# Constant-readiness waits at the start of the vector and tensor streams of a fused state-space scan and top-2 mixture-of-experts layer

A Trainium2 kernel in raw Bass, reviewed for correctness before it was run.

## The reference

~~~python
import numpy as np
import jax
import jax.numpy as jnp
def _softmax(x, axis=-1):
    return jax.nn.softmax(x, axis=axis)
def _gelu(x):
    return jax.nn.gelu(x, approximate=True)
def _silu(x):
    return jax.nn.silu(x)
def _sigmoid(x):
    return jax.nn.sigmoid(x)
def _layernorm(x, axis=-1, eps=1e-05):
    m = jnp.mean(x, axis=axis, keepdims=True)
    v = jnp.var(x, axis=axis, keepdims=True)
    return (x - m) / jnp.sqrt(v + eps)
def _scatter_add(tgt, idx, src, axis=0):
    return tgt.at[idx].add(src)
def _segment_sum(src, seg, n):
    return jax.ops.segment_sum(src, seg, n)
kernel_name = 'mk_seq_preln_d1_jaxref_r8_66da82'
def setup_inputs(seed: int=0):
    np.random.seed(seed)
    _w = jnp.asarray
    def _L0_attn_setup():
        import jax, jax.numpy as jnp
        import numpy as np
        key = jax.random.key(seed)
        ks = jax.random.split(key, 6)
        Bsz, S, H, N = (4, 512, 128, 32)
        return {'x': jax.random.normal(ks[0], (Bsz, S, H), jnp.float32), 'A': jax.random.normal(ks[1], (N, N), jnp.float32) * 0.01, 'Bm': jax.random.normal(ks[2], (N, N), jnp.float32) * 0.01, 'C': jax.random.normal(ks[3], (H, N), jnp.float32) * 0.01, 'D': jnp.full((H,), 0.01, jnp.float32), 'W_in': jax.random.normal(ks[4], (N, H), jnp.float32) / np.sqrt(H).astype(np.float32), 'b_in': jnp.zeros((N,), jnp.float32)}
    _L0_attn_in = _L0_attn_setup()
    def _L0_ffn_setup():
        import jax, jax.numpy as jnp
        import numpy as np
        D_MODEL = 128
        NUM_EXPERTS = 8
        HIDDEN = 512
        TOP_K = 2
        key = jax.random.key(seed)
        ks = jax.random.split(key, 6)
        x = jax.random.normal(ks[0], (2, 128, D_MODEL), dtype=jnp.float32)
        gate_w = jax.random.normal(ks[1], (NUM_EXPERTS, D_MODEL), dtype=jnp.float32) * (1.0 / np.sqrt(D_MODEL))
        w1 = jax.random.normal(ks[2], (NUM_EXPERTS, HIDDEN, D_MODEL), dtype=jnp.float32) * (1.0 / np.sqrt(D_MODEL))
        b1 = jax.random.normal(ks[3], (NUM_EXPERTS, HIDDEN), dtype=jnp.float32) * 0.01
        w2 = jax.random.normal(ks[4], (NUM_EXPERTS, D_MODEL, HIDDEN), dtype=jnp.float32) * (1.0 / np.sqrt(HIDDEN))
        b2 = jax.random.normal(ks[5], (NUM_EXPERTS, D_MODEL), dtype=jnp.float32) * 0.01
        return {'x': x, 'gate_w': gate_w, 'w1': w1, 'b1': b1, 'w2': w2, 'b2': b2}
    _L0_ffn_in = _L0_ffn_setup()
    _d = {'L0_attn_x': _L0_attn_in['x'], 'L0_attn_A': _L0_attn_in['A'], 'L0_attn_Bm': _L0_attn_in['Bm'], 'L0_attn_C': _L0_attn_in['C'], 'L0_attn_D': _L0_attn_in['D'], 'L0_attn_W_in': _L0_attn_in['W_in'], 'L0_attn_b_in': _L0_attn_in['b_in'], 'L0_ffn_gate_w': _L0_ffn_in['gate_w'], 'L0_ffn_w1': _L0_ffn_in['w1'], 'L0_ffn_b1': _L0_ffn_in['b1'], 'L0_ffn_w2': _L0_ffn_in['w2'], 'L0_ffn_b2': _L0_ffn_in['b2']}
    _x0 = _d['L0_attn_x']
    _d['L0_attn_x'] = jax.random.normal(jax.random.fold_in(jax.random.key(seed), 1), (16, 256, 128), dtype=_x0.dtype)
    del _x0
    return _d
def reference(L0_attn_x, L0_attn_A, L0_attn_Bm, L0_attn_C, L0_attn_D, L0_attn_W_in, L0_attn_b_in, L0_ffn_gate_w, L0_ffn_w1, L0_ffn_b1, L0_ffn_w2, L0_ffn_b2):
    def _L0_attn_ref(x, A, Bm, C, D, W_in, b_in):
        import jax, jax.numpy as jnp
        import numpy as np
        u = jnp.einsum('bsh,nh->bsn', x, W_in) + b_in
        uB = jnp.einsum('bsn,mn->bsm', u, Bm)
        def step(h, uB_t):
            h = h @ A + uB_t
            return (h, h)
        h0 = jnp.zeros((x.shape[0], A.shape[0]), x.dtype)
        _, hs = jax.lax.scan(step, h0, jnp.swapaxes(uB, 0, 1))
        hs = jnp.swapaxes(hs, 0, 1)
        return jnp.einsum('bsn,hn->bsh', hs, C) + D
    def _L0_ffn_ref(x, gate_w, w1, b1, w2, b2):
        import jax, jax.numpy as jnp
        import numpy as np
        D_MODEL = 128
        NUM_EXPERTS = 8
        HIDDEN = 512
        TOP_K = 2
        B, S, D = x.shape
        xf = x.reshape(-1, D)
        T = xf.shape[0]
        gate_logits = xf @ gate_w.T
        gate_probs = jax.nn.softmax(gate_logits, axis=-1)
        topk_scores, topk_idx = jax.lax.top_k(gate_probs, TOP_K)
        topk_scores = topk_scores / jnp.sum(topk_scores, axis=-1, keepdims=True)
        combine = jnp.zeros((T, NUM_EXPERTS), dtype=x.dtype)
        combine = combine.at[jnp.arange(T)[:, None], topk_idx].set(topk_scores)
        h = jax.nn.relu(jnp.einsum('td,ehd->teh', xf, w1) + b1)
        expert_out = jnp.einsum('teh,edh->ted', h, w2) + b2
        out = jnp.einsum('ted,te->td', expert_out, combine)
        return out.reshape(B, S, D)
    x = L0_attn_x
    x = x + _L0_attn_ref(_layernorm(x, axis=-1), L0_attn_A, L0_attn_Bm, L0_attn_C, L0_attn_D, L0_attn_W_in, L0_attn_b_in)
    x = x + _L0_ffn_ref(_layernorm(x, axis=-1), L0_ffn_gate_w, L0_ffn_w1, L0_ffn_b1, L0_ffn_w2, L0_ffn_b2)
    return x
_drawn_inputs = setup_inputs
def setup_inputs(seed=0):
    import zlib
    import numpy as np
    out = dict(_drawn_inputs(seed))
    spreads = {'L0_attn_D': (0.009999999776482582, 0.6), 'L0_attn_b_in': (0.0, 0.8)}
    factors = {'L0_attn_A': 8.0,
     'L0_attn_Bm': 3.528,
     'L0_attn_C': 3.329,
     'L0_attn_W_in': 3.179,
     'L0_ffn_b1': 8.0,
     'L0_ffn_b2': 8.0}
    for name, (base, spread) in spreads.items():
        noise = np.random.default_rng([zlib.crc32(name.encode()), seed]).standard_normal(out[name].shape)
        drawn = base * np.exp(spread * noise) if base else spread * noise
        out[name] = jnp.asarray(drawn.astype(out[name].dtype))
    for name, factor in factors.items():
        out[name] = (out[name] * factor).astype(out[name].dtype)
    return out
~~~

## The kernel before

This version deadlocked:

~~~text
DeadlockException: Deadlock detected!
simulate(): machine quiescent with 18 timeline(s) still parked — deadlock:
  core 0 I-1062: parked on SemWait { wait: SyncWait { sync_type: semaphore, id: 106, ant_name: Some("s_pool"), wait_mode: sem_ge_imm, wait_value: Some(3), wait_reg: None }, receive_overhead_ns: 7 }
  core 0 I-1063: parked on DeviceAcquire { device: Engine { engine: DVE, component: WAIT_STAGE }, role: OTHER, parts: DeviceParts { mask: 65535, mode: 0 } }
  core 0 I-1064: parked on DeviceAcquire { device: Engine { engine: DVE, component: WAIT_STAGE }, role: OTHER, parts: DeviceParts { mask: 65535, mode: 0 } }
  core 0 I-1065: parked on DeviceAcquire { device: Engine { engine: DVE, component: WAIT_STAGE }, role: OTHER, parts: DeviceParts { mask: 65535, mode: 0 } }
  core 0 I-1067: parked on DeviceAcquire { device: Engine { engine: DVE, component: WAIT_STAGE }, role: OTHER, parts: DeviceParts { mask: 65535, mode: 0 } }
  core 0 I-1069: parked on DeviceAcquire { device: Engine { engine: DVE, component: WAIT_STAGE }, role: OTHER, parts: DeviceParts { mask: 65535, mode: 0 } }
  core 0 I-1070: parked on DeviceAcquire { device: Engine { engine: DVE, component: WAIT_STAGE }, role: OTHER, parts: DeviceParts { mask: 65535, mode: 0 } }
  core 0 I-1072: parked on DeviceAcquire { device: Engine { engine: DVE, component: WAIT_STAGE }, role: OTHER, parts: DeviceParts { mask: 65535, mode: 0 } }
[cut]
~~~

~~~python
import concourse.bass as bass
from concourse import mybir
from contextlib import ExitStack
FP32 = mybir.dt.float32
ALU = mybir.AluOpType
ACT = mybir.ActivationFunctionType
AX = mybir.AxisListType
P = 128
D = 128
N = 32
J = 4
TILES = 8
COLS = TILES * J
SEQ_CHUNKS = 64
SEQS = 2
G = 4
GT = TILES // G
DOUBLINGS = 6
E = 8
HID = 512
HC = HID // P
EPS = 1e-5
TOKENS = TILES * J * P
TOP = 2
B = 2 * P
UB = B // P
NB = (TOP * TOKENS + E * (B - 1)) // B
NU = NB * UB
ROW = D + E
WST = HID + HC * D + HC + 1
RING = 4
LOOPED = (NB - RING + 1) // RING * RING
HALF = TOKENS // 2
FP16 = mybir.dt.float16
BF16 = mybir.dt.bfloat16
I32 = mybir.dt.int32
def build(nc, x, A, AT, BmT, Bm, CT, Dv, W_in, b_in, gateT, wall, xg, out):
    ctx = ExitStack()
    with ctx:
        def sb(name, shape, dt=FP32):
            return ctx.enter_context(nc.sbuf_tensor(name, shape, dt))
        def sem(name):
            return ctx.enter_context(nc.semaphore(name))
        bank = [ctx.enter_context(nc.psum_tensor(f"bank{k}", [P, 512], FP32)) for k in range(8)]
        x_sb = sb("x_sb", [P, TILES, J, D])
        A_sb = sb("A_sb", [N, N])
        AT_sb = sb("AT_sb", [N, N])
        BmT_sb = sb("BmT_sb", [N, N])
        Bm_sb = sb("Bm_sb", [N, N])
        CT_sb = sb("CT_sb", [N, D])
        Win_sb = sb("Win_sb", [N, D])
        bin_sb = sb("bin_sb", [N, 1])
        Dbc = sb("Dbc", [P, D])
        gateT_sb = sb("gateT_sb", [D, E])
        w_sb = sb("w_sb", [P, E, WST])
        ident = sb("ident", [P, P])
        eiota = sb("eiota", [P, COLS, E])
        lower = sb("lower", [P, P], BF16)
        ones = sb("ones", [P, P], BF16)
        restart = sb("restart", [P, E, COLS])
        steps = sb("steps", [P, E, TOKENS // B])
        biota = sb("biota", [1, NB, E])
        riota = sb("riota", [P, P], FP16)
        uiota = sb("uiota", [P, NU], FP16)
        code = sb("code", [P, TOP * COLS])
        spare = sb("spare", [P, NB, UB])
        zrow = sb("zrow", [P, ROW])
        Apow = sb("Apow", [N, J + 1, N])
        ATpow = sb("ATpow", [N, J + 1, N])
        ATrep = sb("ATrep", [N, J + 1, G, N])
        sq = sb("sq", [N, DOUBLINGS, 2, N])
        sqrep = sb("sqrep", [N, DOUBLINGS, G, N])
        bd = sb("bd", [P, DOUBLINGS, P])
        Gst = sb("Gst", [D, (2 * J - 1) * N])
        Msum = sb("Msum", [N, J, N])
        v0 = sb("v0", [N, 1])
        BA = sb("BA", [N, P])
        hbias = sb("hbias", [P, 1])
        bdC = sb("bdC", [P, J, D])
        Rc = sb("Rc", [P, J, D])
        stats = sb("stats", [P, COLS, 6])
        mean = sb("mean", [P, COLS])
        var = sb("var", [P, COLS])
        sd = sb("sd", [P, COLS])
        rs = sb("rs", [P, COLS])
        tn = sb("tn", [P, COLS])
        xh = sb("xh", [P, TILES, J, ROW])
        xhT = sb("xhT", [D, TILES, J, P])
        hloc = sb("hloc", [P, TILES, P])
        ebuf = sb("ebuf", [P, GT * SEQS, SEQ_CHUNKS + 1])
        cbuf = sb("cbuf", [P, GT, P])
        lg = sb("lg", [P, COLS, E])
        ex = sb("ex", [P, COLS, E])
        pr = sb("pr", [P, COLS, E])
        oh = sb("oh", [P, TOP, COLS, E])
        both = sb("both", [P, COLS, E], BF16)
        r1 = sb("r1", [P, 6, COLS])
        tot = sb("tot", [P, E, COLS])
        upto = sb("upto", [P, E, COLS])
        cmp_ = sb("cmp_", [P, E, TOKENS // B])
        nblk = sb("nblk", [P, E])
        cum = sb("cum", [P, E])
        first = sb("first", [P, E])
        bcmp = sb("bcmp", [1, NB, E])
        bexp = sb("bexp", [1, NB])
        bexp_i = sb("bexp_i", [1, NB], I32)
        slot = sb("slot", [P, TOP * COLS])
        slot_i = sb("slot_i", [P, 3, TOP * COLS], I32)
        s_in = sb("s_in", [P, 2, TOP * COLS])
        R = sb("R", [P, TOP * COLS, P], FP16)
        O = sb("O", [P, TOP * COLS, NU], FP16)
        dc = sb("dc", [P, 2, NU])
        idx = sb("idx", [P, NU], I32)
        xr = sb("xr", [P, RING, UB, ROW])
        xgT = sb("xgT", [D, 2, B])
        wst = sb("wst", [P, 2, WST])
        hsb = sb("hsb", [P, HC, B])
        yT = sb("yT", [D, B])
        ys = sb("ys", [P, 2, UB, D])
        s_small = sem("s_small")
        s_x = [sem(f"s_x{i}") for i in range(2)]
        s_w = sem("s_w")
        s_const = sem("s_const")
        s_id = sem("s_id")
        s_pool = sem("s_pool")
        s_pe = sem("s_pe")
        s_v = sem("s_v")
        s_a = sem("s_a")
        s_set = sem("s_set")
        s_st = sem("s_st")
        s_var = sem("s_var")
        s_sd = sem("s_sd")
        s_xh = sem("s_xh")
        s_T = sem("s_T")
        s_xhT = sem("s_xhT")
        s_H = sem("s_H")
        s_hloc = sem("s_hloc")
        s_e = sem("s_e")
        s_sc = sem("s_sc")
        s_car = sem("s_car")
        s_y = sem("s_y")
        s_x2 = sem("s_x2")
        s_xd = sem("s_xd")
        s_T2 = sem("s_T2")
        s_xhT2 = sem("s_xhT2")
        s_g = sem("s_g")
        s_exp = sem("s_exp")
        s_lgm = sem("s_lgm")
        s_zero = sem("s_zero")
        s_both = sem("s_both")
        s_rank = sem("s_rank")
        s_share = sem("s_share")
        s_res = sem("s_res")
        s_rows = sem("s_rows")
        s_RO = sem("s_RO")
        s_idx = sem("s_idx")
        s_be = sem("s_be")
        s_dec = sem("s_dec")
        s_gat = [sem(f"s_gat{k}") for k in range(RING)]
        s_tx = sem("s_tx")
        s_xgT = sem("s_xgT")
        s_wst = sem("s_wst")
        s_up = sem("s_up")
        s_h = sem("s_h")
        s_dn = sem("s_dn")
        s_yT = sem("s_yT")
        s_ot = sem("s_ot")
        s_ys = sem("s_ys")
        s_sca = [sem(f"s_sca{k}") for k in range(2)]
        block = ctx.enter_context(nc.Block())
        x_v = x.rearrange("(i q j) d -> i q (j d)", q=P, j=J)
        out_v = out[0:TOKENS, :].rearrange("(i q j) d -> i q (j d)", q=P, j=J)
        xg_v = xg[0:TOKENS, :].rearrange("(i q j) w -> i q j w", q=P, j=J)
        CONSTS = 3 + 6 + 2 * TOP + 2
        SMALL = 9 + G
        def scattered(k, turn=0):
            return 16 * UB * (turn * (RING // 2) + k // 2 + 2)
        @block.sync
        def _(sp):
            for h in range(2):
                sp.dma_start(x_sb[:, 4 * h:4 * h + 4, :, :].rearrange("q i j d -> q i (j d)"),
                             x_v[4 * h:4 * h + 4].rearrange("i q n -> q i n")).then_inc(s_x[h], 16)
            sp.dma_start(w_sb[:, :, :], wall).then_inc(s_w, 16)
            with sp.Fori(0, TILES) as i:
                sp.wait_ge(s_x2, i + 1)
                sp.dma_start(out_v[bass.ds(i, 1)].rearrange("a q n -> q (a n)"),
                             x_sb[:, bass.ds(i, 1), :, :].rearrange("q a j d -> q (a j d)")).then_inc(s_res, 16)
            with sp.Fori(0, TILES) as i:
                sp.wait_ge(s_xh, TILES + i + 1)
                sp.dma_start(xg_v[bass.ds(i, 1), :, :, 0:D].rearrange("a q j d -> q (a j) d"),
                             xh[:, bass.ds(i, 1), :, 0:D].rearrange("q a j d -> q (a j) d")).then_inc(s_rows, 16)
            sp.wait_ge(s_share, 1)
            for i in range(TILES):
                sp.dma_start(xg_v[i, :, :, D:ROW], xh[:, i, :, D:ROW]).then_inc(s_rows, 16)
        @block.gpsimd
        def _(pool):
            nc.gpsimd.memset(ident[:], 0.0).then_inc(s_id, 1)
            nc.gpsimd.memset(bdC[:], 0.0).then_inc(s_id, 1)
            pool.wait_ge(s_id, 2)
            nc.gpsimd.affine_select(out=ident[:], in_=ident[:], compare_op=ALU.not_equal, fill=1.0, base=0,
                                    pattern=[[-1, P]], channel_multiplier=1).then_inc(s_pool, 1)
            nc.gpsimd.memset(zrow[:], 0.0).then_inc(s_zero, 1)
            pool.wait_ge(s_zero, 1)
            for u in range(UB):
                past = TOKENS + P * u
                nc.gpsimd.dma_start(out[past:past + P, :], zrow[:, 0:D]).then_inc(s_sca[0], 16)
                nc.gpsimd.dma_start(xg[past:past + P, :], zrow[:, :]).then_inc(s_sca[1], 16)
            nc.gpsimd.memset(ones[:], 1.0).then_inc(s_const, 1)
            nc.gpsimd.memset(lower[:], 1.0).then_inc(s_const, 1)
            nc.gpsimd.memset(restart[:], 1.0).then_inc(s_const, 1)
            def count(dst, pattern, base=0, q=0):
                nc.gpsimd.iota(dst, pattern, base=base, channel_multiplier=q,
                               allow_small_or_imprecise_dtypes=True).then_inc(s_const, 1)
            count(eiota[:], [[0, COLS], [-1, E]], base=E)
            count(steps[:], [[0, E], [B, TOKENS // B]])
            count(biota[:], [[1, NB], [0, E]])
            count(riota[:], [[1, P]])
            count(uiota[:], [[1, NU]])
            for m in range(2 * TOP):
                count(code[:, m * COLS // 2:(m + 1) * COLS // 2], [[J * P, TILES // 2], [1, J]],
                      base=1 if m % 2 else -HALF, q=J)
            count(spare[:], [[0, NB], [P, UB]], base=TOKENS - HALF, q=1)
            pool.wait_ge(s_const, 3)
            nc.gpsimd.affine_select(out=lower[:], in_=lower[:], compare_op=ALU.is_gt, fill=0.0, base=0,
                                    pattern=[[1, P]], channel_multiplier=-1).then_inc(s_const, 1)
            nc.gpsimd.affine_select(out=restart[:], in_=restart[:], compare_op=ALU.not_equal, fill=0.0, base=0,
                                    pattern=[[0, E], [1, COLS]], channel_multiplier=0).then_inc(s_const, 1)
            pool.wait_ge(s_small, 16 * SMALL)
            with pool.Fori(0, TILES) as i:
                for h in range(2):
                    pool.wait_ge(s_x[h], 16)
                pool.wait_ge(s_xh, i + 1)
                nc.gpsimd.tensor_tensor(x_sb[:, i, :, :], x_sb[:, i, :, :],
                                        Dbc[:, :].unsqueeze(1).to_broadcast([P, J, D]), ALU.add).then_inc(s_xd, 1)
            def gather(b):
                if b >= RING:
                    pool.wait_ge(s_ys, b - RING + 1)
                for u in range(UB):
                    nc.gpsimd.indirect_dma_start(
                        out=xr[:, b % RING, u, :], out_offset=None, in_=xg,
                        in_offset=bass.IndirectOffsetOnAxis(ap=idx[:, UB * b + u:UB * b + u + 1], axis=0),
                    ).then_inc(s_gat[b % RING], 16)
            def scatter(b):
                pool.wait_ge(s_ys, b + 1)
                pool.wait_ge(s_sca[(b + 1) % 2], scattered(b - 1))
                for u in range(UB):
                    nc.gpsimd.indirect_dma_start(
                        out=out, in_=ys[:, b % 2, u, :], in_offset=None, compute_op=ALU.add,
                        out_offset=bass.IndirectOffsetOnAxis(ap=idx[:, UB * b + u:UB * b + u + 1], axis=0),
                    ).then_inc(s_sca[b % 2], 16)
            pool.wait_ge(s_dec, 1)
            pool.wait_ge(s_rows, 16 * 2 * TILES)
            pool.wait_ge(s_sca[1], 16 * UB)
            for b in range(RING - 1):
                gather(b)
            pool.wait_ge(s_res, 16 * TILES)
            for b in range(NB):
                if b + RING - 1 < NB:
                    gather(b + RING - 1)
                scatter(b)
            for b in (NB - 2, NB - 1):
                pool.wait_ge(s_sca[b % 2], scattered(b))
        @block.scalar
        def _(act):
            for dst, src in ((A_sb, A), (AT_sb, AT), (BmT_sb, BmT), (Bm_sb, Bm), (CT_sb, CT), (Win_sb, W_in),
                             (bin_sb, b_in), (gateT_sb, gateT)):
                act.dma_start(dst[:, :], src).then_inc(s_small, 16)
            act.dma_start(Dbc[:, :], Dv.rearrange("(a d) -> a d", a=1).to_broadcast([P, D])).then_inc(s_small, 16)
            act.wait_ge(s_id, 2)
            for g in range(G):
                act.dma_start(bdC[N * g:N * g + N, g, :], CT).then_inc(s_small, 16)
            def root(layer):
                act.wait_ge(s_var, layer + 1)
                nc.scalar.activation(sd[:, :], var[:, :], ACT.Sqrt).then_inc(s_sd, 1)
            root(0)
            with act.Fori(0, TILES) as i:
                act.wait_ge(s_T, i + 1)
                nc.scalar.activation(xhT[:, i, :, :], bank[0][:, :], ACT.Identity).then_inc(s_xhT, 1)
                act.wait_ge(s_H, i + 1)
                nc.scalar.activation(hloc[:, i, :], bank[1][:, 0:P], ACT.Identity,
                                     bias=hbias[:, :]).then_inc(s_hloc, 1)
            root(1)
            with act.Fori(0, TILES) as i:
                act.wait_ge(s_T2, i + 1)
                nc.scalar.activation(xhT[:, i, :, :], bank[0][:, :], ACT.Identity).then_inc(s_xhT2, 1)
            act.wait_ge(s_lgm, 1)
            nc.scalar.activation(ex[:, :, :], lg[:, :, :], ACT.Exp).then_inc(s_exp, 1)
            def stage(b, k):
                e = nc.scalar.value_load(bexp_i[0:1, bass.ds(b, 1)], min_val=0, max_val=E - 1)
                nc.scalar.activation(wst[:, k % 2, :], w_sb[:, bass.ds(e, 1), :].rearrange("p a n -> p (a n)"),
                                     ACT.Identity).then_inc(s_wst, 1)
            def hidden(b, k):
                for c in range(HC):
                    act.wait_ge(s_up, HC * b + c + 1)
                    nc.scalar.activation(hsb[:, c, :], bank[c][:, 0:B], ACT.Relu,
                                         bias=wst[:, k % 2, WST - 1 - HC + c:WST - HC + c]).then_inc(s_h, 1)
            act.wait_ge(s_w, 16)
            act.wait_ge(s_be, 1)
            stage(0, 0)
            stage(1, 1)
            act.wait_ge(s_wst, 2)
            hidden(0, 0)
            with act.Fori(0, LOOPED // RING) as turn:
                for k in range(RING):
                    b = RING * turn + k
                    hidden(b + 1, k + 1)
                    stage(b + 2, k)
                    act.wait_ge(s_wst, b + 3)
            for b in range(LOOPED, NB):
                if b + 1 < NB:
                    hidden(b + 1, b + 1)
                if b + 2 < NB:
                    stage(b + 2, b)
                    act.wait_ge(s_wst, b + 3)
        @block.vector
        def _(dve):
            chain = [0]
            def link(ins):
                chain[0] += 1
                ins.then_inc(s_v, 1)
                dve.wait_ge(s_v, chain[0])
            nc.vector.memset(Gst[:], 0.0)
            nc.vector.memset(bd[:], 0.0)
            link(nc.vector.memset(ebuf[:], 0.0))
            dve.wait_ge(s_small, 16 * SMALL)
            dve.wait_ge(s_pool, 3)
            nc.vector.tensor_copy(Apow[:, 0, :], ident[0:N, 0:N])
            nc.vector.tensor_copy(ATpow[:, 0, :], ident[0:N, 0:N])
            nc.vector.tensor_copy(Apow[:, 1, :], A_sb[:, :])
            nc.vector.tensor_copy(ATpow[:, 1, :], AT_sb[:, :]).then_inc(s_set, 1)
            S = bank[7]
            dve.wait_ge(s_pe, 1)
            nc.vector.tensor_copy(v0[:, :], bank[5][0:N, 0:1])
            for k in range(2, J + 1):
                dve.wait_ge(s_pe, k)
                nc.vector.tensor_copy(Apow[:, k, :], S[0:N, 0:N])
                nc.vector.tensor_copy(ATpow[:, k, :], S[0:N, N:2 * N]).then_inc(s_set, 1)
            link(nc.vector.tensor_copy(sq[:, 0, :, :].rearrange("n a m -> n (a m)"), S[0:N, 0:2 * N]))
            for k in range(J + 1):
                nc.vector.tensor_copy(ATrep[:, k, :, :], ATpow[:, k, :].unsqueeze(1).to_broadcast([N, G, N]))
            nc.vector.tensor_copy(Msum[:, 0, :], Apow[:, 0, :])
            link(nc.vector.tensor_tensor(Msum[:, 1, :], Apow[:, 0, :], Apow[:, 1, :], ALU.add))
            link(nc.vector.tensor_tensor(Msum[:, 2, :], Msum[:, 1, :], Apow[:, 2, :], ALU.add))
            nc.vector.tensor_tensor(Msum[:, 3, :], Msum[:, 2, :], Apow[:, 3, :], ALU.add).then_inc(s_set, 1)
            for k in range(DOUBLINGS):
                nc.vector.tensor_copy(sqrep[:, k, :, :],
                                      sq[:, k, 1, :].unsqueeze(1).to_broadcast([N, G, N])).then_inc(s_set, 1)
                dve.wait_ge(s_pe, J + 1 + k)
                if k < DOUBLINGS - 1:
                    nc.vector.tensor_copy(sq[:, k + 1, :, :].rearrange("n a m -> n (a m)"), S[0:N, 0:2 * N])
                for g in range(G):
                    last = nc.vector.tensor_copy(bd[N * g:N * g + N, k, N * g:N * g + N],
                                                 S[N * g:N * g + N, 2 * N:3 * N])
                if k < DOUBLINGS - 1:
                    link(last)
                else:
                    last.then_inc(s_set, 1)
            dve.wait_ge(s_pe, J + 1 + DOUBLINGS)
            nc.vector.tensor_copy(BA[:, :], S[0:N, 0:P]).then_inc(s_set, 1)
            dve.wait_ge(s_pe, J + 2 + DOUBLINGS)
            nc.vector.tensor_copy(Gst[:, (J - 1) * N:(2 * J - 1) * N], S[:, 0:J * N])
            nc.vector.tensor_copy(hbias[:, :], S[:, J * N:J * N + 1]).then_inc(s_set, 1)
            dve.wait_ge(s_pe, J + 3 + DOUBLINGS)
            nc.vector.tensor_copy(Rc[:, :, :].rearrange("n j d -> n (j d)"), bank[6][:, :]).then_inc(s_set, 1)
            def statistics(i, src):
                for j in range(J):
                    last = nc.vector.bn_stats(stats[:, bass.ds(J * i + j, 1), :].rearrange("p a s -> p (a s)"),
                                              src[:, i, j, :])
                last.then_inc(s_st, 1)
            def moments(layer):
                dve.wait_ge(s_st, TILES * (layer + 1))
                nc.vector.tensor_tensor(mean[:, :], stats[:, :, 1], stats[:, :, 4], ALU.add)
                nc.vector.tensor_tensor(tn[:, :], stats[:, :, 1], stats[:, :, 4], ALU.subtract)
                link(nc.vector.tensor_tensor(var[:, :], stats[:, :, 2], stats[:, :, 5], ALU.add))
                nc.vector.tensor_scalar(mean[:, :], mean[:, :], 0.5, None, ALU.mult)
                link(nc.vector.tensor_tensor(tn[:, :], tn[:, :], tn[:, :], ALU.mult))
                link(nc.vector.tensor_scalar(tn[:, :], tn[:, :], 0.25, EPS, ALU.mult, ALU.add))
                nc.vector.scalar_tensor_tensor(var[:, :], var[:, :], 1.0 / D, tn[:, :],
                                               ALU.mult, ALU.add).then_inc(s_var, 1)
                dve.wait_ge(s_sd, layer + 1)
                link(nc.vector.reciprocal(rs[:, :], sd[:, :]))
                link(nc.vector.tensor_tensor(tn[:, :], rs[:, :], rs[:, :], ALU.mult))
                link(nc.vector.tensor_tensor(tn[:, :], tn[:, :], var[:, :], ALU.mult))
                link(nc.vector.tensor_scalar(tn[:, :], tn[:, :], -0.5, 1.5, ALU.mult, ALU.add))
                link(nc.vector.tensor_tensor(rs[:, :], rs[:, :], tn[:, :], ALU.mult))
            def normalise(i, src):
                for j in range(J):
                    last = nc.vector.tensor_scalar(xh[:, i, j, 0:D], src[:, i, j, :],
                                                   mean[:, bass.ds(J * i + j, 1)], rs[:, bass.ds(J * i + j, 1)],
                                                   ALU.subtract, ALU.mult)
                last.then_inc(s_xh, 1)
            for h in range(2):
                dve.wait_ge(s_x[h], 16)
            with dve.Fori(0, TILES) as i:
                statistics(i, x_sb)
            moments(0)
            with dve.Fori(0, TILES) as i:
                normalise(i, x_sb)
            dve.wait_ge(s_hloc, TILES)
            for g in range(G):
                last = nc.vector.tensor_copy(
                    ebuf[N * g:N * g + N, :, 1:],
                    hloc[P - N:P, GT * g:GT * g + GT, :].rearrange("n t (s c) -> n (t s) c", s=SEQS))
            last.then_inc(s_e, 1)
            for k in range(DOUBLINGS):
                step = 1 << k
                dve.wait_ge(s_sc, k + 1)
                dve.wait_ge(s_e, k + 1)
                nc.vector.tensor_tensor(
                    ebuf[:, :, 1 + step:], ebuf[:, :, 1 + step:],
                    bank[2][:, 0:GT * P].rearrange("n (s c) -> n s c", c=SEQ_CHUNKS)[:, :, 0:SEQ_CHUNKS - step],
                    ALU.add).then_inc(s_e, 1)
            dve.wait_ge(s_e, DOUBLINGS + 1)
            nc.vector.tensor_copy(cbuf[:, :, :].rearrange("n t (s c) -> n (t s) c", s=SEQS),
                                  ebuf[:, :, 0:SEQ_CHUNKS]).then_inc(s_car, 1)
            dve.wait_ge(s_xd, TILES)
            for i in range(TILES):
                dve.wait_ge(s_y, i + 1)
                x_tile = x_sb[:, i, :, :].rearrange("q j d -> q (j d)")
                nc.vector.tensor_tensor(x_tile, x_tile, bank[i % 2][:, :], ALU.add).then_inc(s_x2, 1)
                dve.wait_ge(s_x2, i + 1)
                statistics(i, x_sb)
            moments(1)
            with dve.Fori(0, TILES) as i:
                normalise(i, x_sb)
            dve.wait_ge(s_const, CONSTS)
            dve.wait_ge(s_g, 1)
            def wide(a, n=E):
                return a.unsqueeze(2).to_broadcast([P, a.shape[1], n])
            G3 = bank[5][:, 0:COLS * E].rearrange("p (t e) -> p t e", e=E)
            link(nc.vector.tensor_reduce(r1[:, 0, :], G3, AX.X, ALU.max))
            nc.vector.tensor_tensor(lg[:, :, :], G3, wide(r1[:, 0, :]), ALU.subtract).then_inc(s_lgm, 1)
            dve.wait_ge(s_lgm, 1)
            link(nc.vector.scalar_tensor_tensor(pr[:, :, :], lg[:, :, :], 0.0, eiota[:, :, :],
                                                ALU.is_equal, ALU.mult))
            link(nc.vector.tensor_reduce(r1[:, 1, :], pr[:, :, :], AX.X, ALU.max))
            link(nc.vector.tensor_tensor(oh[:, 0, :, :], eiota[:, :, :], wide(r1[:, 1, :]), ALU.is_equal))
            link(nc.vector.scalar_tensor_tensor(pr[:, :, :], oh[:, 0, :, :], -3e38, lg[:, :, :], ALU.mult, ALU.add))
            link(nc.vector.tensor_reduce(r1[:, 2, :], pr[:, :, :], AX.X, ALU.max))
            link(nc.vector.tensor_tensor(pr[:, :, :], pr[:, :, :], wide(r1[:, 2, :]), ALU.is_equal))
            link(nc.vector.tensor_tensor(pr[:, :, :], pr[:, :, :], eiota[:, :, :], ALU.mult))
            link(nc.vector.tensor_reduce(r1[:, 3, :], pr[:, :, :], AX.X, ALU.max))
            link(nc.vector.tensor_tensor(oh[:, 1, :, :], eiota[:, :, :], wide(r1[:, 3, :]), ALU.is_equal))
            nc.vector.tensor_tensor(both[:, :, :], oh[:, 0, :, :], oh[:, 1, :, :], ALU.add).then_inc(s_both, 1)
            dve.wait_ge(s_exp, 1)
            link(nc.vector.tensor_reduce(r1[:, 4, :], ex[:, :, :], AX.X, ALU.add))
            link(nc.vector.reciprocal(r1[:, 4, :], r1[:, 4, :]))
            dve.wait_ge(s_both, 1)
            link(nc.vector.tensor_tensor(pr[:, :, :], ex[:, :, :], wide(r1[:, 4, :]), ALU.mult))
            link(nc.vector.tensor_tensor(pr[:, :, :], pr[:, :, :], both[:, :, :], ALU.mult))
            link(nc.vector.tensor_reduce(r1[:, 4, :], pr[:, :, :], AX.X, ALU.add))
            link(nc.vector.reciprocal(r1[:, 4, :], r1[:, 4, :]))
            nc.vector.tensor_tensor(xh[:, :, :, D:ROW].rearrange("q i j e -> q (i j) e"), pr[:, :, :],
                                    wide(r1[:, 4, :]), ALU.mult).then_inc(s_share, 1)
            dve.wait_ge(s_rank, 1)
            link(nc.vector.tensor_copy(tot[:, :, :], bank[7][:, 0:COLS * E].rearrange("p (t e) -> p e t", e=E)))
            link(nc.vector.tensor_tensor_scan(upto[:, :, :].rearrange("p e t -> p (e t)"),
                                              restart[:, :, :].rearrange("p e t -> p (e t)"),
                                              tot[:, :, :].rearrange("p e t -> p (e t)"), 0.0, ALU.mult, ALU.add))
            nc.vector.tensor_tensor(tot[:, :, :], upto[:, :, :], tot[:, :, :], ALU.subtract)
            link(nc.vector.tensor_tensor(cmp_[:, :, :], wide(upto[:, :, COLS - 1], TOKENS // B), steps[:, :, :],
                                         ALU.is_gt))
            link(nc.vector.tensor_reduce(nblk[:, :], cmp_[:, :, :], AX.X, ALU.add))
            link(nc.vector.tensor_tensor_scan(cum[:, :], ones[:, 0:E], nblk[:, :], 0.0, ALU.mult, ALU.add))
            link(nc.vector.tensor_tensor(first[:, :], cum[:, :], nblk[:, :], ALU.subtract))
            nc.vector.tensor_tensor(bcmp[:, :, :], biota[:, :, :], cum[0:1, :].unsqueeze(1).to_broadcast([1, NB, E]),
                                    ALU.is_ge)
            link(nc.vector.scalar_tensor_tensor(tot[:, :, :], wide(first[:, :], COLS), float(B), tot[:, :, :],
                                                ALU.mult, ALU.add))
            link(nc.vector.tensor_reduce(bexp[:, :], bcmp[:, :, :], AX.X, ALU.add))
            nc.vector.tensor_scalar(bexp_i[:, :], bexp[:, :], float(E - 1), None, ALU.min).then_inc(s_be, 1)
            link(nc.vector.tensor_tensor(lg[:, :, :], bank[6][:, 0:COLS * E].rearrange("p (t e) -> p t e", e=E),
                                         tot[:, :, :].rearrange("p e t -> p t e"), ALU.add))
            for k in range(TOP):
                link(nc.vector.tensor_tensor(oh[:, k, :, :], oh[:, k, :, :], lg[:, :, :], ALU.mult))
            link(nc.vector.tensor_reduce(slot[:, :], oh[:, :, :, :].rearrange("p k t e -> p (k t) e"), AX.X, ALU.add))
            link(nc.vector.tensor_copy(slot_i[:, 0, :], slot[:, :]))
            nc.vector.tensor_scalar(slot_i[:, 1, :], slot_i[:, 0, :], P - 1, None, ALU.bitwise_and)
            link(nc.vector.tensor_scalar(slot_i[:, 2, :], slot_i[:, 0, :], P.bit_length() - 1, None,
                                         ALU.logical_shift_right))
            link(nc.vector.tensor_copy(s_in[:, :, :], slot_i[:, 1:3, :]))
            with dve.Fori(0, TOP * COLS // 8) as t:
                for m in range(8):
                    n = 8 * t + m
                    nc.vector.tensor_scalar(R[:, bass.ds(n, 1), :].rearrange("p a r -> p (a r)"), riota[:, :],
                                            s_in[:, 0, bass.ds(n, 1)], None, ALU.is_equal)
                    last = nc.vector.tensor_scalar(O[:, bass.ds(n, 1), :].rearrange("p a u -> p (a u)"), uiota[:, :],
                                                   s_in[:, 1, bass.ds(n, 1)], code[:, bass.ds(n, 1)],
                                                   ALU.is_equal, ALU.mult)
                last.then_inc(s_RO, 1)
            dve.wait_ge(s_idx, 1)
            a = bank[4][:, 0:NU]
            nc.vector.scalar_tensor_tensor(dc[:, 1, :], a, 0.0, spare[:, :, :].rearrange("p b u -> p (b u)"),
                                           ALU.is_equal, ALU.mult)
            link(nc.vector.tensor_scalar(dc[:, 0, :], a, 0.0, -1.0, ALU.is_gt, ALU.mult))
            link(nc.vector.scalar_tensor_tensor(dc[:, 0, :], a, float(HALF), dc[:, 0, :], ALU.add, ALU.add))
            nc.vector.tensor_tensor(idx[:, :], dc[:, 0, :], dc[:, 1, :], ALU.add).then_inc(s_dec, 1)
            def rows_in(b, k):
                dve.wait_ge(s_tx, b + 1)
                nc.vector.tensor_copy(xgT[:, k % 2, :], bank[6][:, 0:B]).then_inc(s_xgT, 1)
            def rows_out(turn, k):
                b = RING * turn + k
                dve.wait_ge(s_dn, b + 1)
                nc.vector.tensor_scalar(yT[:, :], bank[4][:, 0:B], wst[:, k % 2, WST - 1:WST], None,
                                        ALU.add).then_inc(s_yT, 1)
                e = nc.vector.value_load(bexp_i[0:1, bass.ds(b, 1)], min_val=0, max_val=E - 1)
                dve.wait_ge(s_ot, b + 1)
                dve.wait_ge(s_sca[k % 2], scattered(k - 2, turn))
                for u in range(UB):
                    last = nc.vector.tensor_scalar(ys[:, k % 2, u, :], bank[5][:, u * P:u * P + P],
                                                   xr[:, k, u, bass.ds(e + D, 1)], None, ALU.mult)
                last.then_inc(s_ys, 1)
            dve.wait_ge(s_wst, 2)
            rows_in(0, 0)
            rows_in(1, 1)
            with dve.Fori(0, LOOPED // RING) as turn:
                for k in range(RING):
                    b = RING * turn + k
                    rows_out(turn, k)
                    rows_in(b + 2, k)
            for b in range(LOOPED, NB):
                turn, k = b // RING, b % RING
                rows_out(turn, k)
                if b + 2 < NB:
                    rows_in(b + 2, k)
        @block.tensor
        def _(pe):
            S = bank[7]
            mm = nc.tensor.matmul
            pe.wait_ge(s_small, 16 * SMALL)
            pe.wait_ge(s_pool, 3)
            pe.wait_ge(s_set, 1)
            mm(bank[5][0:N, 0:1], BmT_sb[:, :], bin_sb[:, :], start=True, stop=True).then_inc(s_pe, 1)
            for k in range(2, J + 1):
                pe.wait_ge(s_set, k - 1)
                mm(S[0:N, 0:N], AT_sb[:, :], Apow[:, k - 1, :], start=True, stop=True)
                mm(S[0:N, N:2 * N], A_sb[:, :], ATpow[:, k - 1, :], start=True, stop=True).then_inc(s_pe, 1)
            for k in range(DOUBLINGS):
                pe.wait_ge(s_set, J + 2 + k)
                mm(S[0:N, 0:N], sq[:, k, 1, :], sq[:, k, 0, :], start=True, stop=True)
                mm(S[0:N, N:2 * N], sq[:, k, 0, :], sq[:, k, 1, :], start=True, stop=True)
                mm(S[:, 2 * N:3 * N], sqrep[:, k, :, :].rearrange("n g m -> n (g m)"), ident[0:N, 0:N],
                   start=True, stop=True).then_inc(s_pe, 1)
            base = J + 1 + DOUBLINGS
            pe.wait_ge(s_set, base + 1)
            mm(S[0:N, 0:P], Bm_sb[:, :], Apow[:, 0:J, :].rearrange("n j m -> n (j m)"),
               start=True, stop=True).then_inc(s_pe, 1)
            pe.wait_ge(s_set, base + 2)
            mm(S[:, 0:P], Win_sb[:, :], BA[:, :], start=True, stop=True)
            mm(S[:, P:P + 1], Msum[:, :, :].rearrange("n j m -> n (j m)"), v0[:, :],
               start=True, stop=True).then_inc(s_pe, 1)
            for j in range(J):
                last = mm(bank[6][:, j * D:j * D + D], ATrep[:, j + 1, :, :].rearrange("n g m -> n (g m)"),
                          CT_sb[:, :], start=True, stop=True)
            last.then_inc(s_pe, 1)
            pe.wait_ge(s_set, base + 4)
            for i in range(TILES):
                pe.wait_ge(s_xh, i + 1)
                for j in range(J):
                    last = nc.tensor.transpose(bank[0][:, j * P:j * P + P], xh[:, i, j, 0:D], ident[:, :])
                last.then_inc(s_T, 1)
                pe.wait_ge(s_xhT, i + 1)
                for j in range(J):
                    last = mm(bank[1][:, 0:P], Gst[:, (J - 1 - j) * N:(2 * J - 1 - j) * N], xhT[:, i, j, :],
                              start=(j == 0), stop=(j == J - 1))
                last.then_inc(s_H, 1)
            for k in range(DOUBLINGS):
                pe.wait_ge(s_e, k + 1)
                mm(bank[2][:, 0:GT * P].rearrange("n (s c) -> n s c", c=SEQ_CHUNKS), bd[:, k, :], ebuf[:, :, 1:],
                   start=True, stop=True).then_inc(s_sc, 1)
            pe.wait_ge(s_car, 1)
            for i in range(TILES):
                g = i // GT
                if i >= 2:
                    pe.wait_ge(s_x2, i - 1)
                mm(bank[i % 2][:, :], hloc[:, i, :], bdC[:, :, :].rearrange("n j d -> n (j d)"),
                   start=True, stop=False)
                mm(bank[i % 2][:, :], cbuf[N * g:N * g + N, i % GT, :],
                   Rc[N * g:N * g + N, :, :].rearrange("n j d -> n (j d)"), start=False, stop=True).then_inc(s_y, 1)
            pe.wait_ge(s_x2, TILES)
            for i in range(TILES):
                pe.wait_ge(s_xh, TILES + i + 1)
                for j in range(J):
                    last = nc.tensor.transpose(bank[0][:, j * P:j * P + P], xh[:, i, j, 0:D], ident[:, :])
                last.then_inc(s_T2, 1)
                pe.wait_ge(s_xhT2, i + 1)
                for j in range(J):
                    c = (J * i + j) * E
                    last = mm(bank[5][:, c:c + E], xhT[:, i, j, :], gateT_sb[:, :], start=True, stop=True)
            last.then_inc(s_g, 1)
            pe.wait_ge(s_const, CONSTS)
            pe.wait_ge(s_both, 1)
            mm(bank[6][:, 0:COLS * E], lower[:, :], both[:, :, :].rearrange("p t e -> p (t e)"), start=True, stop=True)
            mm(bank[7][:, 0:COLS * E], ones[:, :], both[:, :, :].rearrange("p t e -> p (t e)"),
               start=True, stop=True).then_inc(s_rank, 1)
            for n in range(TOP * COLS):
                if n % 8 == 0:
                    pe.wait_ge(s_RO, n // 8 + 1)
                last = mm(bank[4][:, 0:NU], R[:, n, :], O[:, n, :], start=(n == 0), stop=(n == TOP * COLS - 1))
            last.then_inc(s_idx, 1)
            def rows_in(turn, k):
                pe.wait_ge(s_gat[k], 16 * UB * (turn + 1))
                for u in range(UB):
                    last = nc.tensor.transpose(bank[6][:, u * P:u * P + P], xr[:, k, u, 0:D], ident[:, :])
                last.then_inc(s_tx, 1)
            def up(b, k):
                pe.wait_ge(s_wst, b + 1)
                pe.wait_ge(s_xgT, b + 1)
                for c in range(HC):
                    mm(bank[c][:, 0:B], wst[:, k % 2, c * P:c * P + P], xgT[:, k % 2, :],
                       start=True, stop=True).then_inc(s_up, 1)
            def down(b, k):
                for c in range(HC):
                    pe.wait_ge(s_h, HC * b + c + 1)
                    last = mm(bank[4][:, 0:B], wst[:, k % 2, HID + c * D:HID + c * D + D], hsb[:, c, :],
                              start=(c == 0), stop=(c == HC - 1))
                last.then_inc(s_dn, 1)
            def rows_out(b):
                pe.wait_ge(s_yT, b + 1)
                for u in range(UB):
                    last = nc.tensor.transpose(bank[5][:, u * P:u * P + P], yT[:, u * P:u * P + P], ident[:, :])
                last.then_inc(s_ot, 1)
            rows_in(0, 0)
            pe.wait_ge(s_xgT, 1)
            rows_in(0, 1)
            up(0, 0)
            down(0, 0)
            with pe.Fori(0, LOOPED // RING) as turn:
                for k in range(RING):
                    b = RING * turn + k
                    up(b + 1, k + 1)
                    rows_out(b)
                    rows_in(turn + (k + 2) // RING, (k + 2) % RING)
                    down(b + 1, k + 1)
            for b in range(LOOPED, NB):
                if b + 1 < NB:
                    up(b + 1, b + 1)
                rows_out(b)
                if b + 2 < NB:
                    rows_in((b + 2) // RING, (b + 2) % RING)
                if b + 1 < NB:
                    down(b + 1, b + 1)
def kernel(L0_attn_x, L0_attn_A, L0_attn_Bm, L0_attn_C, L0_attn_D, L0_attn_W_in, L0_attn_b_in,
           L0_ffn_gate_w, L0_ffn_w1, L0_ffn_b1, L0_ffn_w2, L0_ffn_b2):
    import numpy as np
    import concourse.bacc as bacc
    from concourse.bass_utils import run_bass_kernel_spmd
    a = [np.asarray(v) for v in (L0_attn_x, L0_attn_A, L0_attn_Bm, L0_attn_C, L0_attn_D, L0_attn_W_in, L0_attn_b_in,
                                 L0_ffn_gate_w, L0_ffn_w1, L0_ffn_b1, L0_ffn_w2, L0_ffn_b2)]
    x, A, Bm, C, Dv, W_in, b_in, gate_w, w1, b1, w2, b2 = a
    laid = {
        "x": x.reshape(TILES * J * P, D), "A": A, "AT": A.T, "BmT": Bm.T, "Bm": Bm, "CT": C.T, "Dv": Dv,
        "W_in": W_in, "b_in": b_in.reshape(N, 1), "gateT": gate_w.T,
        "wall": np.concatenate([w1.transpose(2, 0, 1),
                                w2.transpose(0, 2, 1).reshape(E, HC, P, D).transpose(2, 0, 1, 3).reshape(P, E, HC * D),
                                b1.reshape(E, HC, P).transpose(2, 0, 1), b2.T.reshape(D, E, 1)], axis=2),
    }
    laid = {k: np.ascontiguousarray(v) for k, v in laid.items()}
    nc = bacc.Bacc("TRN2", target_bir_lowering=False, num_devices=1)
    args = [nc.dram_tensor(k, v.shape, mybir.dt.float32, kind="ExternalInput").ap() for k, v in laid.items()]
    by = dict(zip(laid, args))
    out = nc.dram_tensor("out", (TOKENS + B, D), mybir.dt.float32, kind="ExternalOutput").ap()
    xg = nc.dram_tensor("xg", (TOKENS + B, ROW), mybir.dt.float32, kind="Internal").ap()
    build(nc, by["x"], by["A"], by["AT"], by["BmT"], by["Bm"], by["CT"], by["Dv"], by["W_in"], by["b_in"],
          by["gateT"], by["wall"], xg, out)
    r = run_bass_kernel_spmd(nc, [laid], core_ids=[0])
    return r.results[0]["out"][0:TOKENS].reshape(x.shape)
~~~

## The change

The kernel computes a pre-norm linear-recurrence layer followed by a pre-norm top-2-of-8 expert layer in one hand-synchronised program. Tokens are sorted into 39 blocks of 256 slots per expert, gathered, passed through double-buffered expert weights and scatter-added onto the residual. The revision makes the vector and tensor engines wait for `s_pool` to reach 1, which is the single increment posted when the identity matrix is ready. `ones`, `lower`, `restart` and the iotas are covered by `s_const`.

~~~diff
--- before.py
+++ after.py
@@ -322,9 +322,9 @@
             nc.vector.memset(Gst[:], 0.0)
             nc.vector.memset(bd[:], 0.0)
             link(nc.vector.memset(ebuf[:], 0.0))
             dve.wait_ge(s_small, 16 * SMALL)
-            dve.wait_ge(s_pool, 3)
+            dve.wait_ge(s_pool, 1)
             nc.vector.tensor_copy(Apow[:, 0, :], ident[0:N, 0:N])
             nc.vector.tensor_copy(ATpow[:, 0, :], ident[0:N, 0:N])
             nc.vector.tensor_copy(Apow[:, 1, :], A_sb[:, :])
             nc.vector.tensor_copy(ATpow[:, 1, :], AT_sb[:, :]).then_inc(s_set, 1)
@@ -527,9 +527,9 @@
         def _(pe):
             S = bank[7]
             mm = nc.tensor.matmul
             pe.wait_ge(s_small, 16 * SMALL)
-            pe.wait_ge(s_pool, 3)
+            pe.wait_ge(s_pool, 1)
             pe.wait_ge(s_set, 1)
             mm(bank[5][0:N, 0:1], BmT_sb[:, :], bin_sb[:, :], start=True, stop=True).then_inc(s_pe, 1)
             for k in range(2, J + 1):
                 pe.wait_ge(s_set, k - 1)
~~~

## The check

The check is the build for the chip, then a run in the instruction-level simulator with its race detector on. The run must end, and the outputs must be finite and agree with the reference within bounds. The ways it can end:

A. it passes
B. a data race: two accesses to the same memory (SBUF, PSUM or DRAM) that nothing orders, a PSUM bank conflict among them
C. a semaphore race: a wait that different increments can meet, or an increment or clear that is not ordered with a wait and can change what the wait sees
D. deadlock or hang: instructions wait on each other for ever, whether the build finds the cycle, the simulator stops, or the run times out
E. NaN or inf turns up in an output or on the way
F. wrong values: finite, but they differ from the reference by more than the check allows
G. a read of memory that was never written or still holds another tile's data, or an access out of bounds
H. the build refuses the kernel: no space, an operand or instruction that the hardware rules do not allow, or a check of the builder such as low-precision accumulation
I. the chip stops the program with an error

## The review, before the run

**The changed waits.** `s_pool` has one increment, on the `affine_select` that finishes `ident`. The value 1 is therefore reachable and sufficient for every reader of `ident`. `lower`, `restart` and the iotas post to `s_const`: 3 memsets, 10 iotas and 2 selects make 15, which equals `CONSTS`. Their DVE and PE readers wait for `CONSTS`.

**Setup counts.**
- `s_small` receives 8+1+4 = 13 loads, equal to `SMALL`.
- `s_set` reaches 4 after the powers, 5 after `Msum`, 6..11 with `sqrep`, 12 with the last `bd`, then 13, 14 and 15. PE waits for 6+k, 12, 13 and 15.
- `s_pe` reaches 4, then 5..10, then 11, 12 and 13, and matches the DVE waits.
- Bank 7 is rewritten only after DVE has copied it.

**Scan and norm.** `s_st` reaches 8 and 16, and `s_xh` 8 and 16. Banks 0 and 1 pass from ACT to the y matmuls through `s_hloc` and `s_car`. The GpSimd add to `x_sb` sits between `s_xh` and `s_xd`. The chunk algebra (`Gst`, `bd`, `Rc`) agrees with h = hA + uB.

**Routing.** NB = 10232//256 = 39 covers the worst case. Codes lie in [-2048, 2048] without 0 for real tokens, so they are exact in fp16. Empty slots decode to rows 4096..4351, which are zeroed in `out` and `xg`. Rows within one block are distinct, so the two scatters of a block do not overlap.

**DMA counts.** `s_rows` reaches 256 and `s_res` 128. `scattered(-2)` = `scattered(-1)` = 32, which are the zero fills. The zero fill of `out` reaches scatter 0 through the DVE wait on `s_sca[0]` and then `s_ys`. Each parity is waited at its full total before it grows.

**Expert loop buffers.**
- `xgT` and bank 6: PE `up(b+1)` waits for `s_xgT` ≥ b+2 before the transposes of b+2.
- Banks 0..3 and `hsb`: `down(b)` waits for all of `s_h`, and `up(b+1)` follows it.
- Bank 4 and `yT`: `rows_out(b)` waits for `s_yT` before `down(b+1)`.
- Bank 5, `xr` and `ys`: covered by `s_yT`, `s_ys` and `s_sca`.
- The loop covers blocks 0..35 and the tail 36..38 on ACT, DVE and PE. No wait cycle was found.

**Least trust: `wst`.** It has two slots. ACT's `stage(b + 2, k)` rewrites all 1029 columns of the slot that block b used, including column 1028, the output bias. That column is read by DVE in `rows_out`: `nc.vector.tensor_scalar(yT[:, :], bank[4][:, 0:B], wst[:, k % 2, WST - 1:WST], None,`.

Take b = 0.
- ACT runs `hidden(1, 1)`, whose last wait is `s_up` ≥ 8, and then `stage(2, 0)` into slot 0.
- PE order is `down(0, 0)`, `up(1, 1)`, `rows_out(0)`. `s_up` = 8 proves that `down(0)` finished reading the weights. It comes before PE's own `pe.wait_ge(s_yT, b + 1)`.
- `up(1, 1)` also waits for `s_xgT` ≥ 2. That is DVE's `rows_in(1, 1)`, issued before `rows_out(0, 0)`.
- DVE's bias read waits only for `s_dn` ≥ 1.

After `down(0)` there are two independent paths: DVE reading slot 0's bias, and PE `up(1)` leading to ACT overwriting that slot. ACT waits for neither `s_yT` nor `s_ys`. For general b, the newest DVE work known to `up(b+1)` is `rows_in(b+1)`, which follows `rows_out(b-1)` but precedes `rows_out(b)`. The write-after-read is therefore unordered for every b with a `stage(b+2)`.

In time the DVE read probably comes first, since four matmuls and ACT work precede the overwrite, so values would probably still be right. A detector that asks for an ordering edge should report it. A wait on `s_yT` ≥ b+1 before `stage(b+2)` would close it.

**Numerics and build.** One Newton step refines the reciprocal square root, and top-2 ties go to the lower index. The earlier version already reached the simulator, and only wait values changed.

A 0.22, B 0.65, C 0.04, D 0.03, E 0.01, F 0.02, G 0.01, H 0.01, I 0.01

Forecast: B

## The result

The version failed with a data race.

~~~text
RaceCondition: Single-core race (core 0)
WRITE(wst) without proper synchronization with prior op READ(wst) which is DVE instruction #407, but this WRITE is only synchronized with DVE instructions through #406.
Prior Instruction I-1848 : DVE TensorScalarPtr wait:S[s_dn]>=R[DVE_tmp_1845] out=[dt.float32@yT_set:[[256, 128], [1, 256]]] in=[dt.float32@bank4_set:[[512, 128], [1, 256]], dt.float32@wst_set+1028:[[2058, 128], [1, 1]]] op0=AluOpType.add reverse0=False op1=AluOpType.bypass reverse1=False apply_transpose=False is_tensor_scalar_addr=False is_scalar_tensor_tensor=False is_tensor_tensor_scan=False negate_second_output=False  update:S[s_yT]++1
Current Instruction I-898 : ACT Activation out=[dt.float32@wst_set:[[2058, 128], [1, 1029]]] in=[dt.float32@w_sb_set:R[Activation_tmp_896][[8232, 128], [1, 1029]], 0, 1, 0] func=ActivationFunctionType.Identity  update:S[s_wst]++1
~~~

## The repair

A later version passed the same check. Against the failing version:

~~~diff
--- before.py
+++ after.py
@@ -304,12 +304,14 @@
                 for k in range(RING):
                     b = RING * turn + k
                     hidden(b + 1, k + 1)
+                    act.wait_ge(s_yT, b + 1)
                     stage(b + 2, k)
                     act.wait_ge(s_wst, b + 3)
             for b in range(LOOPED, NB):
                 if b + 1 < NB:
                     hidden(b + 1, b + 1)
                 if b + 2 < NB:
+                    act.wait_ge(s_yT, b + 1)
                     stage(b + 2, b)
                     act.wait_ge(s_wst, b + 3)
         @block.vector
~~~

## Which parts matter

Each of these was run through the same check:

- only the part of the repair at lines 307 to 307 (from `stage(b + 2, k)`) of the failing version: failed with a data race, as before
- only the part of the repair at lines 313 to 313 (from `stage(b + 2, b)`) of the failing version: failed with a data race, as before

## Why

**The two accesses.** `wst` has two slots of `WST` = 512 + 4·128 + 4 + 1 = 1029 columns. Column 1028 of a slot holds the output bias of the block's expert.

DVE reads it in `rows_out`: `nc.vector.tensor_scalar(yT[:, :], bank[4][:, 0:B], wst[:, k % 2, WST - 1:WST], None,`. ACT rewrites a whole slot in `stage`, `nc.scalar.activation(wst[:, k % 2, :], w_sb[:, bass.ds(e, 1), :].rearrange("p a n -> p (a n)"),`. `stage(b + 2, k)` writes the slot that block b used. The message matches: the read is `wst_set+1028` of width 1, and the write covers 1029 columns.

**What ACT knew.** Before `stage(b + 2, k)`, ACT's last wait on another engine is in `hidden(b + 1, k + 1)`, for `s_up` up to 4(b+2). PE posts that in `up(b + 1, k + 1)`, which waits for `s_wst` and for `s_xgT` ≥ b+2.

The second wait is met by the copy in DVE's `rows_in(b + 1)`. In DVE's code order that copy stands before `rows_out(b)`, where the bias is read. PE's own wait `pe.wait_ge(s_yT, b + 1)` is in its `rows_out(b)`, after `up(b + 1)`, so it adds nothing to `s_up`.

ACT is thus ordered after DVE up to the copy and not after the next instruction. That is how the tool puts it: synchronized "through #406", with the read at "#407". The reported read waits on a register value for `s_dn`, so it belongs to the `Fori` loop. In the tail b is a Python integer. Counting DVE's compute instructions in executed order, with waits and register work left out, makes the copy of `rows_in(1, 1)` the 406th and the bias read of `rows_out(0, 0)` the 407th, so the report fits b = 0 on the first trip.

**The changed lines.** Lowering the `s_pool` waits from 3 to 1 let the streams start, because `s_pool` has a single increment. The racing lines are not in that diff. They were already in the deadlocked version, which stopped during setup.

**The repair.** `act.wait_ge(s_yT, b + 1)` is put before each `stage` that reuses a slot. `s_yT` is incremented by exactly the instruction that reads the bias, once per block. Its reaching b+1 means that the read for block b has completed. This adds the missing ordering edge and does not merely quiet the check.

It adds no cycle. DVE's bias read for block b needs `s_dn` ≥ b+1 from `down(b)`, and neither depends on `stage(b + 2)`. The repaired version passed.

**Both lines are needed.** `LOOPED` = 36 and `NB` = 39. The loop stages blocks 2 to 37, and the tail has one more, `stage(38, 36)` at b = 36. With only the loop wait, that tail stage stays unordered. With only the tail wait, the 36 loop stages do. Each part alone failed with a data race.

The messages of those two runs are not printed, so it is inferred that the remaining site was the one reported. `stage(0, 0)` and `stage(1, 1)` overwrite no slot still in use and need no wait.

## On a chip

The missing order is the same on a chip, though DVE's read would have to be delayed past `up(b + 1)` and ACT's last ReLU of `hidden(b + 1)` before the bytes change. The Trainium skill's "Trainium Architecture — The Big Picture" says that engines run independently and that unsynchronised access to the same memory is a hazard; by the code, a late DVE read would add block b+2's expert bias to block b, silently, and would be wrong only where the two experts differ. No chip run or measured timing is shown, so how often this would happen is unknown.

## The review in hindsight

The review named the cause and chose the right letter. The deciding step was to ask what `s_up` proves about DVE: "the newest DVE work known to `up(b+1)` is `rows_in(b+1)`, which follows `rows_out(b-1)` but precedes `rows_out(b)`". That is the one-instruction gap the tool reports as #406 against #407.

It got there by counting the single bias column read by DVE among the readers of a `wst` slot, beside the weights read by PE. It did not stop at the fact that `s_up` proves `down(b)` finished.

It also separated ordering from timing, saying the values would probably still be right while a detector would object. Its proposed wait, `s_yT` ≥ b+1 before `stage(b+2)`, is the repair that passed, at both sites. The prior counts for `s_pool` and `s_const` were right too. No real flaw is found in the deciding chain.

## What to carry to other kernels

When a double-buffered tile packs operands for several engines, list every reader of the slot down to single columns, and require the overwriting engine to have an edge from each one. A semaphore from one reader carries another engine's progress only up to what that reader had itself waited for, so find the last instruction it covers. Where a loop is followed by an unrolled tail, put the wait in both: here either one alone still raced. After a deadlock is cleared, recheck the code behind it, since the deadlocked run did not reach it.
